# A change to a kernel

A Trainium2 kernel in raw Bass. Each change is traced through the code before it is run; then its result is given, and at the end why.

## The inputs

The reference program's inputs, by name, type and shape:

~~~text
x: float32 [4, 1024, 512]
cond_2048: float32 [4, 1024]
cond_1024: float32 [4, 512]
L0_cond_norm1_g: float32 [512]
L0_cond_norm1_b: float32 [512]
L0_cond_norm2_g: float32 [512]
L0_cond_norm2_b: float32 [512]
L0_cond_Wx: float32 [1024, 512]
L0_cond_bx: float32 [1024]
L0_cond_Wz: float32 [1024, 512]
L0_cond_bz: float32 [1024]
L0_cond_Wf: float32 [512, 1024]
L0_cond_bf: float32 [512]
L0_cond_Wada: float32 [1536, 1024]
L0_cond_bada: float32 [1536]
L0_cond_Wc1: float32 [1024, 1024]
L0_cond_bc1: float32 [1024]
L0_cond_Wc2: float32 [1024, 1024]
L0_cond_bc2: float32 [1024]
L0_cond_Wdbc1: float32 [96, 1024]
L0_cond_Wdt1: float32 [1024, 64]
L0_cond_bdt1: float32 [1024]
L0_cond_Alog1: float32 [1024, 16]
L0_cond_Dp1: float32 [1024]
L0_cond_Wdbc2: float32 [96, 1024]
L0_cond_Wdt2: float32 [1024, 64]
L0_cond_bdt2: float32 [1024]
L0_cond_Alog2: float32 [1024, 16]
L0_cond_Dp2: float32 [1024]
~~~

## The kernel

This version passes the check below. Parts that the changes do not touch are left out, as marked.

~~~python
import math
import concourse.bass as bass
from concourse import mybir
from contextlib import ExitStack
fp32 = mybir.dt.float32
ALU = mybir.AluOpType
ACT = mybir.ActivationFunctionType
B, S, D, E, N, R = 4, 1024, 512, 1024, 16, 64
P = 128
TC = 512
NC = B * S // TC
DT = D // P
ET = E // P
KE = E // P
TB = TC // P
RD = R + 2 * N
LOW = -40.0
EPS = 1e-5
PA, PBZ, PZD, PDP, PBX, NP_ = 0, N, N + 1, N + 2, N + 3, N + 4
NU = 2 * B * ET
def setup_kernel(nc, t, scratch):
    with ExitStack() as ctx:
        def sb(name, shape):
            return ctx.enter_context(nc.sbuf_tensor(name, shape, fp32))
        def sem(name):
            return ctx.enter_context(nc.semaphore(name))
        ident, par = t["ident"], t["par_sb"]
        xn2 = sb("xn2", [P, NC * TB, D])
        wada = xn2[:, 0:24, :].rearrange("p a d -> p (a d)").rearrange("p (k m) -> p k m", k=KE)
        rows = xn2[0:B, 24:31, :]
        wz = sb("wz", [P, KE, D + 1])
        gs = sb("gs", [P, B, 2, D])
        wct = sb("wct", [P, 2, KE, P])
        wcz = sb("wcz", [P, 2, D])
        wczt = sb("wczt", [P, 2, D])
        xin = sb("xin", [P, 2, TB, D])
# ... lines 37 to 43 stand in the diff
        cols = sb("cols", [P, 2, DT])
        bz = sb("bz", [P, KE, 1])
        dbias = sb("dbias", [RD, 2])
        st = sb("st", [P, TB, 6])
        mv = sb("mv", [P, TB, 2])
        ve = sb("ve", [P, TB])
        rs = sb("rs", [P, 2, TB])
        off = sb("off", [P, TB])
        mhalf = sb("mhalf", [P, TB])
        pad = sb("pad", [P, 1])
        ps = [ctx.enter_context(nc.psum_tensor(f"ps{i}", [P, TC], fp32)) for i in range(8)]
        c_in, wada_in, rows_in, fold_in, cols_in = (sem(n) for n in
                                                    ("c_in", "wada_in", "rows_in", "fold_in", "cols_in"))
        wz_in = [sem(f"wz_in{j}") for j in range(2)]
        bz_in, bz_ready = sem("bz_in"), sem("bz_ready")
        wct_in = [sem(f"wct_in{j}") for j in range(2)]
        id_ready, gs_out, gs_in = (sem(n) for n in ("id_ready", "gs_out", "gs_in"))
        cc_step, silu_ready, ada_mm, row_step, par_ready = (sem(n) for n in (
# ... lines 62 to 83 stand in the diff
        def xn_tile(c, d):
            return xn2[:, TB * c:TB * (c + 1), d * P:(d + 1) * P]
        NF = 2 * ET
        FA = 2
        NORM_AT = (5, 6, 8, 9, 10, 12, 13, 14)
        TURN_AT = (6, 7, 9, 10, 11, 13, 14, 15)
        FP = ET + 1
        @block.sync
        def _(sp):
# ... lines 93 to 102 left out
            def gain_round_trip():
                sp.wait_ge(row_step, 5)
                sp.dma_start(scratch["gs"], rows[:, 4:6, :]).then_inc(gs_out, 16)
                sp.wait_ge(gs_out, 16)
                sp.dma_start(gs[:].rearrange("p b m d -> p (b m d)"),
                             scratch["gs"].rearrange("b m d -> (b m d)").partition_broadcast(P)).then_inc(gs_in, 16)
            def store_tokens(c):
                sp.wait_ge(xnt_ready, DT * (c + 1))
                for d in range(DT):
                    sp.dma_start(scratch["xn"][c, :, d, :].rearrange("p (j t) -> p j t", j=TB),
                                 xn_tile(c, d)).then_inc(xnt_first[c] if c < 2 else xnt_out, 16)
# ... lines 114 to 131 stand in the diff
                sp.dma_start(dl[R:R + N, :], scratch["bc"][0, 0, 0:N, :]).then_inc(dl_in, 16)
                for i in range(BR):
                    sp.dma_start(bst[:, i, :], scratch["bc"][0, 0, POOLED[i], :].partition_broadcast(P)).then_inc(b_in[i], 16)
            for f in range(NF):
                if f >= 2:
# ... lines 137 to 140 left out
                if f in (1, 2):
                    half = slice((f - 1) * KE // 2, f * KE // 2)
                    sp.dma_start(wada[:, half, :], t["wadaT"][:, half, :]).then_inc(wada_in, 16)
                if f == FA + 1:
                    gain_round_trip()
# ... lines 146 to 152 stand in the diff
                    load_first_units()
                if f == FP + 4:
                    load_first_products()
                    for h in range(2):
                        sp.wait_ge(xnt_first[h], 16 * DT)
                        sp.dma_start(xn0[:, h], scratch["xn"][h]).then_inc(xn_in[h], 16)
            store_folded(NF - 3)
            store_tokens(NC - 1)
            for g in range(NF - 2, NF):
                store_folded(g)
            sp.wait_ge(proj_ready[1], 2)
# ... lines 164 to 176 stand in the diff
            pool.wait_ge(id_ready, 1)
            nc.gpsimd.affine_select(out=ident[:], in_=ident[:], compare_op=ALU.not_equal, fill=1.0, base=0,
                                    pattern=[[-1, P]], channel_multiplier=1).then_inc(id_ready, 1)
            pool.wait_ge(id_ready, 2)
            nc.gpsimd.memset(dl[R:KD, :], 1.0).then_inc(ones_ready, 1)
            pool.wait_ge(ones_ready, 1)
# ... lines 183 to 189 left out
            for c in range(NC):
# ... lines 191 to 199 left out
                for j in range(TB):
                    last = nc.gpsimd.tensor_tensor(xsk[:, j, :], xin[:, k, j, :], bfb[:], ALU.add)
                last.then_inc(xsk_ready, 1)
                pool.wait_ge(xsk_ready, c + 1)
                pool.dma_start(scratch["xs"][c], xsk[:]).then_inc(xsk_out, 16)
                if c + 2 < NC:
                    pool.wait_ge(n2_ready, TB * (c + 1))
                    pool.dma_start(xin[:, k], t["x"][c + 2]).then_inc(x_in[k], 16)
            pool.wait_ge(xsk_out, 16 * NC)
        @block.scalar
        def _(act):
# ... lines 211 to 219 left out
            nc.scalar.activation(cc[:], cc[:], ACT.Ln, bias=1.0).then_inc(cc_step, 1)
# ... lines 221 to 227 left out
            def transposed_tokens(c):
                for d in range(DT):
                    act.wait_ge(xnt_mm, DT * c + d + 1)
                    nc.scalar.activation(xn_tile(c, d), ps[7][:].rearrange("p (j t) -> p j t", j=TB), ACT.Identity,
                                         scale=cols[:, 0, d:d + 1], bias=cols[:, 1, d:d + 1]).then_inc(xnt_ready, 1)
            def normalised(c):
                act.wait_ge(off_ready, c + 1)
                if c == 0:
                    act.wait_ge(ada_mm, 3)
                for j in range(TB):
# ... lines 238 to 247 stand in the diff
                        act.wait_ge(wczt_mm, f - 1)
                    for h in range(2):
                        nc.scalar.activation(wcz[:, f % 2, h * TC // 2:(h + 1) * TC // 2], fold_bank(f, h)[:, 0:TC // 2],
                                             ACT.Copy).then_inc(wcz_ready, 1)
                    if f == 0:
                        act.wait_ge(fold_in, 32)
                    bcz = par[:, f // ET, f % ET, PBZ:PBZ + 1]
                    nc.scalar.activation(bcz, fold_bank(f, 1)[:, TC // 2:TC // 2 + 1], ACT.Identity,
                                         bias=bcz).then_inc(bcz_ready, 1)
                if f >= 1:
                    act.wait_ge(wczt_mm, f)
                    if f >= 3:
                        act.wait_ge(wcz_out[(f - 1) % 2], 16 * ((f - 1) // 2))
                    nc.scalar.activation(wczt[:, (f - 1) % 2, :], ps[3][:], ACT.Copy).then_inc(wczt_ready, 1)
                if f == ET:
                    nc.scalar.activation(wproj[:, 0].rearrange("p a r -> p (a r)"), ps[5][:, 0:DT * RD],
                                         ACT.Copy).then_inc(proj_ready[0], 1)
                    nc.scalar.activation(dbias[:, 0:1], ps[5][0:RD, DT * RD:DT * RD + 1],
                                         ACT.Copy).then_inc(proj_ready[0], 1)
# ... lines 267 to 277 stand in the diff
            nc.vector.tensor_scalar(cc[:], ct[:], LOW, None, ALU.max).then_inc(cc_step, 1)
            dve.wait_ge(cc_step, 4)
            nc.vector.tensor_tensor(ct[:], ct[:], cc[:], ALU.mult).then_inc(silu_ready, 1)
            dve.wait_ge(par_ready, 1)
            nc.vector.tensor_scalar(par[:, :, :, PA:PA + N].rearrange("p a e n -> p (a e) n"),
# ... lines 283 to 286 left out
            nc.vector.scalar_tensor_tensor(out=rows[:, 3, :], in0=ps[7][0:B, :], scalar=1.0, in1=rows[:, 3, :],
                                           op0=ALU.add, op1=ALU.add).then_inc(row_step, 1)
            nc.vector.tensor_tensor(rows[:, 2, :], ps[6][0:B, :], rows[:, 2, :], ALU.add).then_inc(row_step, 1)
# ... lines 290 to 293 left out
            nc.vector.tensor_tensor(rows[:, 5, :], rows[:, 1, :], rows[:, 2, :], ALU.add).then_inc(row_step, 1)
            dve.wait_ge(ada_mm, 3)
            nc.vector.tensor_tensor(rows[:, 6, :], ps[7][0:B, :], rows[:, 6, :], ALU.add).then_inc(row_step, 1)
            dve.wait_ge(gate_mm, 1)
            nc.vector.tensor_copy(t["gate_sb"][:].rearrange("p m b -> p (m b)"), ps[6][:, 0:DT * B]).then_inc(gate_ready, 1)
            dve.wait_ge(gs_in, 16)
            def normalise(c):
                b, k = c // 2, c % 2
                for half in range(2):
# ... lines 303 to 315 left out
                    nc.vector.tensor_scalar(ve[:], mv[:, :, 1], EPS, None, ALU.add).then_inc(ve_ready, 1)
                    if half == 0:
# ... lines 318 to 321 left out
                        for j in range(TB):
                            dve.wait_ge(n1_ready, TB * c + j + 1)
                            nc.vector.scalar_tensor_tensor(out=xin[:, k, j, :], in0=xin[:, k, j, :], scalar=rs[:, 0, j:j + 1],
                                                           in1=gs[:, b, 1, :], op0=ALU.mult, op1=ALU.add).then_inc(x1_ready, 1)
                    else:
# ... lines 327 to 329 left out
                        nc.vector.scalar_tensor_tensor(out=off[:], in0=mv[:, :, 0], scalar=-1.0, in1=rs[:, 1, :],
                                                       op0=ALU.mult, op1=ALU.mult).then_inc(off_ready, 1)
            for c in range(NC):
                normalise(c)
            dve.wait_ge(wczt_mm, NF)
            nc.vector.tensor_copy(wproj[:, 1].rearrange("p a r -> p (a r)"), ps[6][:, 0:DT * RD]).then_inc(proj_ready[1], 1)
            nc.vector.tensor_copy(dbias[:, 1:2], ps[6][0:RD, DT * RD:DT * RD + 1]).then_inc(proj_ready[1], 1)
            dve.wait_ge(proj_ready[1], 2)
            dve.wait_ge(bcz_ready, NF)
# ... lines 339 to 350 stand in the diff
                pe.wait_ge(silu_ready, 1)
                pe.wait_ge(wada_in, 32)
                for m in range(2):
                    for k in range(KE):
                        last = nc.tensor.matmul(ps[6 + m][0:B, :], ct[:, k * B:(k + 1) * B], wada[:, k, m * D:(m + 1) * D],
# ... lines 356 to 358 left out
                for k in range(KE):
                    last = nc.tensor.matmul(ps[7][0:B, :], ct[:, k * B:(k + 1) * B], wada[:, k, 2 * D:3 * D],
                                            start=(k == 0), stop=(k == KE - 1))
                last.then_inc(ada_mm, 1)
            def transposed(f):
# ... lines 364 to 367 left out
                for k in range(DT):
                    last = nc.tensor.matmul(ps[3][:, k * P:(k + 1) * P], wcz[:, f % 2, k * P:(k + 1) * P],
# ... lines 370 to 372 left out
                for k in range(DT):
                    nc.tensor.matmul(ps[5 + d][:, k * RD:(k + 1) * RD], wcz[:, f % 2, k * P:(k + 1) * P],
                                     wdbc[:, d, e, :], start=(e == 0 and k == 0), stop=(e == ET - 1),
                                     skip_group_check=True)
                pe.wait_ge(bcz_ready, f + 1)
                last = nc.tensor.matmul(ps[5 + d][0:RD, DT * RD:DT * RD + 1], wdbc[:, d, e, :],
# ... lines 379 to 381 left out
            def transpose_tokens(c, d):
                pe.wait_ge(n2_ready, TB * (c + 1))
                if c + d > 0:
                    pe.wait_ge(xnt_ready, DT * c + d)
                for j in range(TB):
# ... lines 387 to 397 stand in the diff
                if f == FA:
                    modulate()
                if f < NF:
                    pe.wait_ge(wct_in[f % 2], 16 * (f // 2 + 1))
                    if f >= 2:
                        pe.wait_ge(bcz_ready, f - 1)
                for k in range(KE):
                    if f == 0 and k % (KE // 2) == 0:
                        pe.wait_ge(wz_in[k // (KE // 2)], 16)
                    if f < NF:
                        nc.tensor.matmul(fold_bank(f, 0)[:, 0:TC // 2], wct[:, f % 2, k, :], wz[:, k, 0:TC // 2],
                                         start=(k == 0), stop=(k == KE - 1))
                        last = nc.tensor.matmul(fold_bank(f, 1)[:, 0:TC // 2 + 1], wct[:, f % 2, k, :],
                                                wz[:, k, TC // 2:TC + 1], start=(k == 0), stop=(k == KE - 1))
                        if k == KE - 1:
                            last.then_inc(fold_mm, 1)
                    if f in TURN_AT and k % 2 == 1:
                        transpose_tokens(TURN_AT.index(f), k // 2)
                if f >= 1:
                    transposed(f - 1)
                if f == FA:
                    pe.wait_ge(row_step, 5)
                    for m in range(DT):
                        last = nc.tensor.matmul(ps[6][:, m * B:(m + 1) * B], rows[:, 6, m * P:(m + 1) * P], ident[0:B, 0:B],
                                                start=True, stop=True, is_transpose=True, skip_group_check=True)
                    last.then_inc(gate_mm, 1)
                if f == 0:
                    pe.wait_ge(fold_in, 32)
                if FP <= f < FP + 2:
                    c = f - FP
# ... lines 428 to 439 stand in the diff
SPREAD = [n for n in range(N) if KINDS[n] == "E"]
SEQ = ET * N
HR = 5
LAG = 4
DR = 2
BR = 4
KD = R + N + 1
def kind(q):
    return KINDS[q % N]
def before(kinds, q):
    return sum(KINDS.count(x) * (q // N) + KINDS[:q % N].count(x) for x in kinds)
# ... lines 451 to 456 left out
def ssm_kernel(nc, t, scratch):
    with ExitStack() as ctx:
        def sb(name, shape):
            return ctx.enter_context(nc.sbuf_tensor(name, shape, fp32))
        def sem(name):
            return ctx.enter_context(nc.semaphore(name))
        ident, par = t["ident"], t["par_sb"]
        cres = sb("cres", [P, N, S])
        bst, dl, xn, wz, wdt = (t[n] for n in ("bst", "dl", "xn0", "wzs", "wdt"))
        hbuf = sb("hbuf", [P, HR, S])
        delta, du = (sb(n, [P, 2, S]) for n in ("delta", "du"))
        soft, ud, yrd, silu, ybuf, dec, dut = (sb(n, [P, S]) for n in (
            "soft", "ud", "yrd", "silu", "ybuf", "dec", "dut"))
        abuf = sb("abuf", [P, 2, S])
        bt = sb("bt", [P, 2, ET, N])
        diag = sb("diag", [P, len(SPREAD), ET, P])
        wf = sb("wf", [P, ET, D])
        wx = sb("wx", [P, D])
        skip, xres = (sb(n, [P, D]) for n in ("skip", "xres"))
        gate = t["gate_sb"]
        y = ctx.enter_context(nc.psum_tensor("y", [P, S], fp32))
        slot = [ctx.enter_context(nc.psum_tensor(f"slot{i}", [P, S], fp32)) for i in range(2)]
        mbw = ctx.enter_context(nc.psum_tensor("mb", [P, S], fp32))
        mb = [mbw[:, 0:TC], mbw[:, TC:S]]
        b_in, wdt_in, wz_in, xn_in, dl_in, ones_ready = (t[n] for n in (
            "b_in", "wdt_in", "wzs_in", "xn_in", "dl_in", "ones_ready"))
        c_in = [sem(f"c_in{n}") for n in range(N)]
        last_in = sem("last_in")
        rest_in, early_in, tile6_in = (sem(n) for n in ("rest_in", "early_in", "tile6_in"))
        wx_in, wf_in, yf_in, yp_in, si_in = (sem(n) for n in (
            "wx_in", "wf_in", "yf_in", "yp_in", "si_in"))
        y_out, yg_out, out_out, si_out = (sem(n) for n in ("y_out", "yg_out", "out_out", "si_out"))
        turned, bt_mm, dut_mm, scaled, bt_ready, dut_ready = (sem(n) for n in (
            "turned", "bt_mm", "dut_mm", "scaled", "bt_ready", "dut_ready"))
        dps_mm, z_mm, mx_mm, ytr_mm, ud_mm, summed, proj_mm = (sem(n) for n in (
            "dps_mm", "z_mm", "mx_mm", "ytr_mm", "ud_mm", "summed", "proj_mm"))
        soft_step, soft_ready, ud_ready, decay_ready, y_read, sig_step, sig_ready = (sem(n) for n in (
            "soft_step", "soft_ready", "ud_ready", "decay_ready", "y_read", "sig_step", "sig_ready"))
        delta_ready, du_ready, scanned, dve_prod, silu_ready, gated, proj_read = (sem(n) for n in (
            "delta_ready", "du_ready", "scanned", "dve_prod", "silu_ready", "gated", "proj_read"))
        pool_b, pool_prod = (sem(n) for n in ("pool_b", "pool_prod"))
        diag_ready = [sem(f"diag_ready{i}") for i in range(len(SPREAD))]
        xc_in, pj_in, dbc_mm, dbc_ready, dbc_out = (sem(n) for n in (
            "xc_in", "pj_in", "dbc_mm", "dbc_ready", "dbc_out"))
        block = ctx.enter_context(nc.Block())
        xc = wf[:, 0:DT, :]
        wproj = wf[:, DT:DT + 2, :].rearrange("p a d -> p (a d)")[:, 0:2 * DT * RD].rearrange(
            "p (a k r) -> p a k r", a=2, k=DT)
        dbias = wf[0:RD, DT:DT + 2, :].rearrange("p a d -> p (a d)")[:, 2 * DT * RD:2 * DT * RD + 2]
        dbc = wf[0:RD, DT + 2:DT + 4, :]
# ... lines 507 to 513 left out
        def half(h):
            return slice(h * TC, (h + 1) * TC)
        def gates(k):
            return k > 0 and backward(k - 1)
        def has_mx(k):
            return not gates(k) and k % (2 * ET) != 0
        def mx_index(k):
            return k // (2 * ET) * ET + (ET - 1 if backward(k) else k % ET - 1)
        def z_step(k):
            return 9 if gates(k) else 7
# ... lines 524 to 530 stand in the diff
            if kind(q) == "V":
                eng.wait_ge(dve_prod, before("V", q + 1))
            else:
                eng.wait_ge(scanned, q + 1)
        def wait_product(eng, q):
            if kind(q) == "V":
# ... lines 537 to 541 left out
        def gated_tile(e):
            if e < DT:
                return xn[:, e // 2, e % 2 * 2:e % 2 * 2 + 2, :].rearrange("p a t -> p (a t)")
# ... lines 545 to 553 left out
        def tail_bank(i):
# ... lines 555 to 559 left out
            return mb[j % 2]
# ... lines 561 to 563 left out
            else:
                eng.wait_ge(yp_in, 48 * (i + 1))
        @block.sync
        def _(sp):
            def load_wz(k):
                sp.dma_start(wz[:], scratch["wz"][wtile(k)]).then_inc(wz_in, 16)
# ... lines 570 to 577 stand in the diff
            def load_tokens(b, h):
                sp.dma_start(xn[:, h], scratch["xn"][2 * b + h]).then_inc(xn_in[h], 16)
            def load_b(i):
                q = POOLED[i]
                g = q // SEQ
                sp.dma_start(bst[:, i % BR, :],
                             scratch["bc"][g % 2, g // 2, q % N, :].partition_broadcast(P)).then_inc(b_in[i % BR], 16)
            def load_c(g, n):
                sp.dma_start(cres[:, n, :],
                             scratch["bc"][g % 2, g // 2, N + n, :].partition_broadcast(P)).then_inc(c_in[n], 16)
            def load_forward_y(k):
                if k < NU - 1 and projection_of(k) is not None:
# ... lines 590 to 595 left out
                sp.dma_start(ybuf[:], scratch["yf"][pair(k)]).then_inc(yf_in, 16)
            def load_outcome(i, landed):
                sp.dma_start(skip_tile(i), scratch["xs"][i // TB, :, i % TB, :]).then_inc(landed, 16)
                sp.dma_start(x_tile(i), t["xT"][i]).then_inc(landed, 16)
            def load_gated(i, landed):
                sp.dma_start(yp_tile(i), scratch["yg"][i // ET].rearrange("e p t -> p e t")[
                    :, :, i % ET * P:(i % ET + 1) * P]).then_inc(landed, 16)
            def store_gated(k):
                sp.wait_ge(gated, pair(k) + 1)
                sp.dma_start(scratch["yg"][k // (2 * ET), k % ET], ybuf[:]).then_inc(yg_out, 16)
            def store_result(i):
                sp.wait_ge(proj_read, i + 1)
                sp.dma_start(t["out"][i], x_tile(i)).then_inc(out_out, 16)
            def load_last_gated(e):
                k = NU - ET + e
# ... lines 611 to 624 stand in the diff
                block_before = projection_of(k - 1) if k > 0 else None
                for c in range(N):
                    q = N * k + c
                    if q >= 2 and kind(q - 2) in "VP" and before("VP", q - 2) + BR < len(POOLED):
                        sp.wait_ge(scanned, q - 1)
# ... lines 630 to 647 stand in the diff
                        if k + 2 < NU:
                            load_wdt(k + 2)
                    if c == 0 and backward(k) and e == ET - 1 and k + 1 < NU:
                        for h in range(2):
                            sp.wait_ge(z_mm, 2 * k + h + 1)
# ... lines 653 to 670 left out
                    if k == NU - 1 and c >= ET:
                        wait_product(sp, q - ET)
                        sp.dma_start(skip_tile(TAIL + c - ET), scratch["xs"][NC - 2 + (c - ET) // TB, :, c % TB, :]).then_inc(rest_in, 16)
# ... lines 674 to 678 left out
                    if c == 5 and k > 0 and not backward(k - 1):
                        sp.wait_ge(y_read, k)
                        sp.dma_start(scratch["yf"][pair(k - 1)], yrd[:]).then_inc(y_out, 16)
                    if c == 5 and k > 0 and has_mx(k - 1) and not backward(k - 1):
                        sp.wait_ge(silu_ready, 2 * mx_index(k - 1) + 2)
                        sp.dma_start(scratch["si"][pair(k - 1)], silu[:]).then_inc(si_out, 16)
# ... lines 685 to 687 left out
                    if c == 6 and block_before is not None:
                        store_result(block_before)
                    if c == 10 and gates(k):
                        store_gated(k - 1)
                        if backward(k):
                            sp.wait_ge(si_out, 16 * (ET - 1) * (b + 1))
                            sp.dma_start(silu[:], scratch["si"][pair(k)]).then_inc(si_in, 16)
                    if c == 11 and block_now is not None and k < NU - 1:
# ... lines 696 to 698 left out
                    if c == 13 and block_now is not None and k < NU - 1:
# ... lines 700 to 714 left out
        def _(pe):
            def delta_product(k):
                pe.wait_ge(wdt_in[k % 2], 16 * (k // 2 + 1))
                pe.wait_ge(dl_in, 48 * (k // ET + 1))
                for h in range(2):
                    if k >= 2 and has_mx(k - 2):
                        pe.wait_ge(silu_ready, 2 * mx_index(k - 2) + h + 1)
                    elif k >= 2 and dbc_job(k - 2) is not None:
                        pe.wait_ge(dbc_ready, 2 * dbc_job(k - 2) + h + 1)
                    elif k >= 2 and h == 0 and projection_of(k - 2) is not None:
# ... lines 725 to 727 left out
                    nc.tensor.matmul(mb[h], wdt[:, k % 2, :], dl[:, half(h)], start=True, stop=True).then_inc(dps_mm, 1)
            def z_part(k, h, ks):
                if 0 in ks:
                    pe.wait_ge(xn_in[h], 16 * (k // (2 * ET) + 1))
# ... lines 732 to 736 left out
                for i in ks:
                    last = nc.tensor.matmul(z_bank(k, h), wz[:, i * P:(i + 1) * P], xn[:, h, i, :],
# ... lines 739 to 741 left out
            def mx_part(k, h, ks):
# ... lines 743 to 745 left out
                for i in ks:
                    last = nc.tensor.matmul(mb[h], wx[:, i * P:(i + 1) * P], xn[:, h, i, :],
# ... lines 748 to 775 left out
            def spread_inflow(q):
                pe.wait_ge(dut_ready, 2 * (q // N) + 2)
                i = SPREAD.index(q % N)
# ... lines 779 to 785 left out
            def turn_b(g):
                bank = mb[0] if g > 0 else slot[1]
                if g > 0:
                    pe.wait_ge(du_ready, 2 * ET * g + 1)
                pe.wait_ge(dl_in, 48 * (g + 1))
                for j in range(ET):
                    last = nc.tensor.matmul(bank[:, j * N:(j + 1) * N], dl[R:R + N, j * P:(j + 1) * P],
                                            ident[R:R + N, R:R + N], start=True, stop=True, is_transpose=True)
                last.then_inc(bt_mm, 1)
            def turn_du(k, h):
# ... lines 796 to 798 left out
                for j in range(TB):
                    last = nc.tensor.matmul(mb[h][:, j * P:(j + 1) * P],
# ... lines 801 to 803 left out
            def transpose_y(k):
                pe.wait_ge(y_read, k + 1)
                pe.wait_ge(yf_in, 16 * (pair(k) + 1))
                for h in range(2):
# ... lines 808 to 815 left out
                    bank = mb[h] if k < NU - 1 else slot[0][:, half(h)]
                    for j in range(TB):
                        nc.tensor.matmul(bank[:, j * P:(j + 1) * P], yrd[:, (TB * h + j) * P:(TB * h + j + 1) * P],
                                         ident[:], start=(j == 0), stop=False, is_transpose=True, skip_group_check=True)
                    for j in range(TB):
                        last = nc.tensor.matmul(bank[:, j * P:(j + 1) * P], ybuf[:, (TB * h + j) * P:(TB * h + j + 1) * P],
# ... lines 822 to 833 stand in the diff
                for m in range(DT):
                    nc.tensor.matmul(bank[:, m * P:(m + 1) * P], wf[:, e, m * P:(m + 1) * P], tokens,
                                     start=(e == 0 and m == 0), stop=False, skip_group_check=True)
            def add_skip(i, bank):
                for m in range(DT):
                    last = nc.tensor.matmul(bank[:, m * P:(m + 1) * P], skip_tile(i)[:, m * P:(m + 1) * P], ident[:],
                                            start=False, stop=True, is_transpose=True, skip_group_check=True)
                last.then_inc(proj_mm, 1)
            def project(i, bank, es):
                if 0 in es:
                    wait_loaded(pe, i)
                    pe.wait_ge(wf_in, 16)
                for e in es:
                    project_tile(bank, e, yp_tile(i)[:, e, :])
                if ET - 1 in es:
                    add_skip(i, bank)
# ... lines 850 to 871 left out
            pe.wait_ge(ones_ready, 1)
# ... lines 873 to 878 left out
            for k in range(NU):
                e, zs = k % ET, z_step(k)
                new_b = (k + 1) % ET == 0
                for c in range(N):
# ... lines 883 to 895 left out
                    if c == 0 and k > 0 and dbc_job(k - 1) is not None:
                        pe.wait_ge(dut_ready, 2 * k + 2)
                        make_dbc(dbc_job(k - 1), 1)
                    if c == 0 and k > 0 and projection_of(k - 1) is not None:
                        project(projection_of(k - 1), mb[0], range(ET // 2, ET))
# ... lines 901 to 913 left out
                    if c == 15 and dbc_job(k) is not None:
                        pe.wait_ge(dut_ready, 2 * (k + 1) + 1)
                        make_dbc(dbc_job(k), 0)
                    if c == 15 and projection_of(k) is not None and k + 1 < NU:
                        pe.wait_ge(dut_ready, 2 * (k + 1) + 1)
                        project(projection_of(k), mb[0], range(0, ET // 2))
                    if k == NU - 1 and c == 1:
                        pe.wait_ge(dut_ready, 2 * NU)
                    if k == NU - 1 and 1 <= c <= 4:
                        project(projection_of(k), mb[1], range(2 * (c - 1), 2 * c))
# ... lines 924 to 939 left out
        def _(act):
# ... lines 941 to 950 left out
            def softplus_end(k):
                act.wait_ge(soft_step, 2 * k + 2)
                nc.scalar.activation(soft[:], soft[:], ACT.Ln, bias=1.0).then_inc(soft_ready, 1)
            def skip_half(k, h):
# ... lines 955 to 958 left out
                nc.scalar.activation(ud[:, half(h)], z_bank(k, h), ACT.Identity, scale=par[:, f // ET, f % ET, PDP:PDP + 1],
                                     bias=par[:, f // ET, f % ET, PZD:PZD + 1]).then_inc(ud_ready, 1)
            def sigmoid_half(k, h):
                i = 2 * mx_index(k) + h
                act.wait_ge(mx_mm, i + 1)
                nc.scalar.activation(soft[:, half(h)], mb[h], ACT.Relu,
                                     bias=par[:, 0, k % ET, PBX:PBX + 1]).then_inc(sig_step, 1)
# ... lines 966 to 968 left out
                nc.scalar.activation(soft[:, half(h)], soft[:, half(h)], ACT.Ln, scale=math.exp(-LOW),
                                     bias=1.0).then_inc(sig_step, 1)
# ... lines 971 to 989 left out
            def copy_bt(g):
                act.wait_ge(bt_mm, g + 1)
                bank = mb[0] if g > 0 else slot[1]
                nc.scalar.activation(bt[:, g % 2].rearrange("p e n -> p (e n)"), bank[:, 0:ET * N],
# ... lines 994 to 1001 left out
                last.then_inc(diag_ready[i], 1)
            def copy_dut(k, h):
                act.wait_ge(dut_mm, 2 * k + h + 1)
                if k > 0:
                    act.wait_ge(turned, before("AE", (k - 1) * N + SPREAD[-1] + 1))
# ... lines 1007 to 1017 stand in the diff
            copy_bt(0)
            make_diagonal(0, 0)
            for h in range(2):
                skip_half(0, h)
            for h in range(2):
                copy_dut(0, h)
            make_diagonal(0, 1)
            for k in range(NU):
                f, zs = wtile(k), z_step(k)
                new_b = (k + 1) % ET == 0
                for c in range(N):
# ... lines 1029 to 1052 left out
                    if c in (0, 1) and k > 0 and dbc_job(k - 1) is not None:
                        evict_dbc(dbc_job(k - 1), c)
# ... lines 1055 to 1073 left out
        def _(pool):
            def inflow(i):
                q = POOLED[i]
                k = q // N
                pool.wait_ge(b_in[i % BR], 16 * (i // BR + 1))
                pool.wait_ge(du_ready, 2 * k + 2)
                nc.gpsimd.tensor_tensor(bst[:, i % BR, :], bst[:, i % BR, :], du[:, k % 2, :], ALU.mult).then_inc(pool_b, 1)
# ... lines 1081 to 1097 left out
        def _(dve):
            def finish_delta(k):
# ... lines 1100 to 1102 left out
                nc.vector.scalar_tensor_tensor(out=delta[:, k % 2, :], in0=mbw[:], scalar=0.0, in1=soft[:],
                                               op0=ALU.max, op1=ALU.add).then_inc(delta_ready, 1)
            def inflow_half(k, h):
# ... lines 1106 to 1111 left out
                nc.vector.scalar_tensor_tensor(out=du[:, k % 2, half(h)], in0=z_bank(k, h),
                                               scalar=par[:, f // ET, f % ET, PBZ:PBZ + 1],
                                               in1=delta[:, k % 2, half(h)], op0=ALU.add, op1=ALU.mult).then_inc(du_ready, 1)
            def silu_half(k, h):
# ... lines 1116 to 1120 left out
                nc.vector.scalar_tensor_tensor(out=silu[:, half(h)], in0=mb[h],
                                               scalar=par[:, 1, k % ET, PBX:PBX + 1],
                                               in1=soft[:, half(h)], op0=ALU.add, op1=ALU.mult).then_inc(silu_ready, 1)
            def gate_y(k):
# ... lines 1125 to 1129 left out
                bank = mbw if k < NU - 1 else slot[0]
                dve.wait_ge(ytr_mm, 2 * pair(k) + 2)
                nc.vector.tensor_tensor(ybuf[:], bank[:], silu[:], ALU.mult).then_inc(gated, 1)
            def finish_result(i, bank):
                for m in range(DT):
                    last = nc.vector.scalar_tensor_tensor(
                        out=x_tile(i)[:, m * P:(m + 1) * P], in0=bank[:, m * P:(m + 1) * P],
                        scalar=gate[:, m, i // ET:i // ET + 1], in1=x_tile(i)[:, m * P:(m + 1) * P],
                        op0=ALU.mult, op1=ALU.add)
                last.then_inc(proj_read, 1)
            def read_projection(i, bank):
                dve.wait_ge(proj_mm, i + 1)
                wait_loaded(dve, i)
                finish_result(i, bank)
# ... lines 1144 to 1146 left out
            for k in range(NU):
                zs = z_step(k)
                step = -1 if backward(k) else 1
                for c in range(N):
# ... lines 1151 to 1155 left out
                    else:
                        dve.wait_ge(pool_b, before("VP", q + 1))
                        decays, inflows = slot[q % 2], bst[:, before("VP", q) % BR, :]
# ... lines 1159 to 1161 left out
                    nc.vector.tensor_tensor_scan(h[:, ::step], decays[:, ::step], inflows[:, ::step], 0.0,
                                                 ALU.mult, ALU.add).then_inc(scanned, 1)
                    if c == 1 and k > 0 and projection_of(k - 1) is not None:
                        read_projection(projection_of(k - 1), mb[0])
# ... lines 1166 to 1175 left out
                    if c == 5 and k == NU - 1:
                        read_projection(projection_of(k), mb[1])
# ... lines 1178 to 1188 left out
def build(nc, t):
    with ExitStack() as ctx:
        scratch = {
            "gs": nc.dram_tensor("gs_s", (B, 2, D), fp32).ap(),
            "wz": nc.dram_tensor("wz_s", (2 * ET, P, D), fp32).ap(),
            "xn": nc.dram_tensor("xn_s", (NC, P, DT, TC), fp32).ap(),
            "dl": nc.dram_tensor("dl_s", (2, NC, R, TC), fp32).ap(),
            "bc": nc.dram_tensor("bc_s", (2, B, 2 * N, S), fp32).ap(),
            "xs": nc.dram_tensor("xs_s", (NC, P, TB, D), fp32).ap(),
            "yf": nc.dram_tensor("yf_s", (B * ET, P, S), fp32).ap(),
            "si": nc.dram_tensor("si_s", (B * ET, P, S), fp32).ap(),
            "yg": nc.dram_tensor("yg_s", (B, ET, P, S), fp32).ap(),
            "wproj": nc.dram_tensor("wproj_s", (P, 2 * DT * RD), fp32).ap(),
            "dbias": nc.dram_tensor("dbias_s", (RD, 2), fp32).ap(),
        }
        t["ident"] = ctx.enter_context(nc.sbuf_tensor("ident", [P, P], fp32))
        t["par_sb"] = ctx.enter_context(nc.sbuf_tensor("par", [P, 2, ET, NP_], fp32))
# ... lines 1206 to 1214 stand in the diff
def kernel(**inputs):
    import numpy as np
    import concourse.bacc as bacc
    from concourse.bass_utils import run_bass_kernel_spmd
    a = {k.replace("L0_cond_", ""): np.asarray(v) for k, v in inputs.items()}
# ... lines 1220 to 1222 left out
    xc = x.reshape(NC, TB, P, D).transpose(0, 2, 1, 3)
    par = np.concatenate([np.concatenate([
        tiles(a[f"Alog{d}"]),
        *(tiles(a[n].reshape(E, 1)) for n in (f"bc{d}", f"bc{d}", f"Dp{d}", "bx"))], axis=2)[:, None]
        for d in (1, 2)], axis=1)
    arrays = {
        "x": np.concatenate([xc, xc[:2]]),
# ... lines 1230 to 1237 left out
        "wdtT": np.concatenate([np.concatenate([
            a[f"Wdt{d}"].reshape(ET, P, R).transpose(0, 2, 1), np.zeros((ET, N, P), np.float32),
# ... lines 1240 to 1256 left out
~~~

## The check

Each version is built for the chip and then run in the instruction-level simulator with its race detector on. The run must end, and the outputs must be finite and agree with the reference within bounds. A version can fail by a data race, a semaphore race, a deadlock, NaN or inf, wrong values, a read of memory that it has not written, or a refusal by the build. The simulator fills memory that was never written with NaN and refuses most reads of bytes that still belong to an earlier tile. The race detector takes semaphore waits and drains, with what follows from them, as order. Queue order serves between TensorE's matmuls and transposes, except in the row-tile case below; on another engine it does not order a compute instruction's write after an earlier compute instruction's read, whatever the distance. It also counts as data races, when nothing orders them, two engines on one PSUM bank and 32-partition quadrant, reads included; two matmuls from different row tiles of one tiling mode into one bank and quadrant; and two Pool instructions in which different Q7 cores both read or both write the same 16 partitions, the cores being counted from each operand's start partition. A wait on an engine's compute instruction covers its earlier compute instructions. Most reads of SBUF or PSUM bytes last written under another tensor's name are refused, padding included.

## Change 1, to the kernel above

~~~diff
--- before.py
+++ after.py
@@ -37,7 +37,7 @@
         xsk = sb("xsk", [P, TB, D])
         wdbc = sb("wdbc", [P, 2, KE, RD])
         wproj = sb("wproj", [P, 2, DT, RD])
-        dbo = sb("dbo", [RD, 2, TC])
+        dbo = sb("dbo", [RD, TC])
         bfb = sb("bfb", [P, D])
         ct = sb("ct", [P, KE * B])
         cc = sb("cc", [P, KE * B])
@@ -62,22 +62,20 @@
             "cc_step", "silu_ready", "ada_mm", "row_step", "par_ready"))
         fold_mm, wcz_ready, bcz_ready, wczt_mm, wczt_ready = (sem(n) for n in (
             "fold_mm", "wcz_ready", "bcz_ready", "wczt_mm", "wczt_ready"))
-        wcz_out = [sem(f"wcz_out{j}") for j in range(2)]
         x_in = [sem(f"x_in{j}") for j in range(2)]
         stats_step, ve_ready, rs_ready, gain_ready, n1_ready, x1_ready, xsk_ready, n2_ready, xsk_out = (
             sem(n) for n in ("stats_step", "ve_ready", "rs_ready", "gain_ready", "n1_ready", "x1_ready",
                              "xsk_ready", "n2_ready", "xsk_out"))
         gate_mm, gate_ready = sem("gate_mm"), sem("gate_ready")
-        off_ready, wproj_out = sem("off_ready"), sem("wproj_out")
+        off_ready = sem("off_ready")
         wdt_in, wz0_in, xn_in, dl_in, b_in, ones_ready = (t[n] for n in (
             "wdt_in", "wzs_in", "xn_in", "dl_in", "b_in", "ones_ready"))
         wz0, wdt, dl, bst, xn0 = (t[n] for n in ("wzs", "wdt", "dl", "bst", "xn0"))
         xnt_mm, xnt_ready = sem("xnt_mm"), sem("xnt_ready")
-        dbc_mm, dbo_ready, proj_ready = ([sem(f"{n}{d}") for d in range(2)] for n in (
-            "dbc_mm", "dbo_ready", "proj_ready"))
-        xnt_out = sem("xnt_out")
+        dbc_mm, dbo_ready, dbo_out = (sem(n) for n in ("dbc_mm", "dbo_ready", "dbo_out"))
+        proj_ready = [sem(f"proj_ready{d}") for d in range(2)]
+        xnt_out, wproj_out, wcz_out = (t[n] for n in ("xnt_out", "wproj_out", "wcz_out"))
         xnt_first = [sem(f"xnt_first{c}") for c in range(2)]
-        dbo_out = [sem(f"dbo_out{j}") for j in range(2)]
         block = ctx.enter_context(nc.Block())
         def fold_bank(f, h):
             return ps[(0, 4)[h] if f % 2 == 0 else (1, 2)[h]]
@@ -114,18 +112,17 @@
             def store_folded(g):
                 sp.wait_ge(wczt_ready, g + 1)
                 sp.dma_start(scratch["wz"][g], wczt[:, g % 2, :]).then_inc(wcz_out[g % 2], 16)
-            def store_projection(d, c):
-                sp.wait_ge(dbo_ready[d], c + 1)
-                sp.dma_start(scratch["dl"][d, c], dbo[0:R, d, :]).then_inc(dbo_out[d], 16)
-                sp.dma_start(scratch["bc"][d, c // 2, :, c % 2 * TC:(c % 2 + 1) * TC],
-                             dbo[R:RD, d, :]).then_inc(dbo_out[d], 16)
+            def store_projection(c):
+                sp.wait_ge(dbo_ready, c + 1)
+                sp.dma_start(scratch["dl"][0, c], dbo[0:R, :]).then_inc(dbo_out, 16)
+                sp.dma_start(scratch["bc"][0, 0, :, c * TC:(c + 1) * TC], dbo[R:RD, :]).then_inc(dbo_out, 16)
             def load_first_units():
                 sp.wait_ge(wcz_out[0], 16)
                 sp.dma_start(wz0[:], scratch["wz"][0]).then_inc(wz0_in, 16)
                 for k in range(2):
                     sp.dma_start(wdt[:, k, :], t["wdtT"][k]).then_inc(wdt_in[k], 16)
             def load_first_products():
-                sp.wait_ge(dbo_out[0], 64)
+                sp.wait_ge(dbo_out, 64)
                 sp.wait_ge(ones_ready, 1)
                 for h in range(2):
                     sp.dma_start(dl[0:R, h * TC:(h + 1) * TC], scratch["dl"][0, h]).then_inc(dl_in, 16)
@@ -146,7 +143,7 @@
                 if f - 1 in TURN_AT:
                     store_tokens(TURN_AT.index(f - 1))
                 if FP + 1 <= f < FP + 3:
-                    store_projection(0, f - FP - 1)
+                    store_projection(f - FP - 1)
                 if f >= 3:
                     store_folded(f - 3)
                 if f == 4:
@@ -164,13 +161,7 @@
             sp.wait_ge(proj_ready[0], 2)
             sp.dma_start(scratch["wproj"], wproj[:].rearrange("p a k r -> p (a k r)")).then_inc(wproj_out, 16)
             sp.dma_start(scratch["dbias"], dbias[:]).then_inc(wproj_out, 16)
-            for c in range(2):
-                store_projection(1, c)
-            for j in range(2):
-                sp.wait_ge(wcz_out[j], 16 * NF // 2)
-            sp.wait_ge(dbo_out[1], 64)
-            sp.wait_ge(wproj_out, 32)
-            sp.wait_ge(xnt_out, 16 * DT * (NC - 2))
+            sp.wait_ge(dbo_out, 64)
         @block.gpsimd
         def _(pool):
             nc.gpsimd.memset(ident[:], 0.0).then_inc(id_ready, 1)
@@ -238,10 +229,10 @@
                     nc.scalar.activation(xn2[:, TB * c + j, :], xin[:, c % 2, j, :], ACT.Identity, scale=rs[:, 1, j:j + 1],
                                          bias=off[:, j:j + 1]).then_inc(n2_ready, 1)
             for f in range(NF + 1):
+                if f in TURN_AT:
+                    transposed_tokens(TURN_AT.index(f))
                 if f in NORM_AT:
                     normalised(NORM_AT.index(f))
-                if f in TURN_AT:
-                    transposed_tokens(TURN_AT.index(f))
                 if f < NF:
                     act.wait_ge(fold_mm, f + 1)
                     if f >= 2:
@@ -267,11 +258,11 @@
                     act.wait_ge(proj_ready[0], 2)
                 if FP <= f < FP + 2:
                     c = f - FP
-                    act.wait_ge(dbc_mm[0], c + 1)
+                    act.wait_ge(dbc_mm, c + 1)
                     if c >= 1:
-                        act.wait_ge(dbo_out[0], 32 * c)
-                    nc.scalar.activation(dbo[:, 0, :], ps[5][0:RD, :], ACT.Identity,
-                                         bias=dbias[:, 0:1]).then_inc(dbo_ready[0], 1)
+                        act.wait_ge(dbo_out, 32 * c)
+                    nc.scalar.activation(dbo[:], ps[5][0:RD, :], ACT.Identity,
+                                         bias=dbias[:, 0:1]).then_inc(dbo_ready, 1)
         @block.vector
         def _(dve):
             dve.wait_ge(c_in, 16)
@@ -339,12 +330,6 @@
             nc.vector.tensor_scalar(par[:, 0, :, PBX], par[:, 0, :, PBX], -LOW, None, ALU.add).then_inc(par_ready, 1)
             nc.vector.tensor_tensor(par[:, :, :, PZD], par[:, :, :, PBZ], par[:, :, :, PDP],
                                     ALU.mult).then_inc(par_ready, 1)
-            for c in range(2):
-                dve.wait_ge(dbc_mm[1], c + 1)
-                if c >= 1:
-                    dve.wait_ge(dbo_out[1], 32 * c)
-                nc.vector.tensor_scalar(dbo[:, 1, :], ps[c % 2][0:RD, :], dbias[:, 1:2], None,
-                                        ALU.add).then_inc(dbo_ready[1], 1)
         @block.tensor
         def _(pe):
             def modulate():
@@ -387,11 +372,11 @@
                     last = nc.tensor.matmul(ps[7][:, j * P:(j + 1) * P], xn2[:, TB * c + j, d * P:(d + 1) * P],
                                             ident[:], start=True, stop=True, is_transpose=True)
                 last.then_inc(xnt_mm, 1)
-            def project(d, c, bank):
+            def project(c):
                 for k in range(DT):
-                    last = nc.tensor.matmul(bank[0:RD, :], wproj[:, d, k, :], xn_tile(c, k),
+                    last = nc.tensor.matmul(ps[5][0:RD, :], wproj[:, 0, k, :], xn_tile(c, k),
                                             start=(k == 0), stop=(k == DT - 1))
-                last.then_inc(dbc_mm[d], 1)
+                last.then_inc(dbc_mm, 1)
             pe.wait_ge(bz_ready, 1)
             pe.wait_ge(id_ready, 2)
             for f in range(NF + 1):
@@ -428,12 +413,8 @@
                     pe.wait_ge(proj_ready[0], 2)
                     pe.wait_ge(xnt_ready, DT * (c + 1))
                     if c >= 1:
-                        pe.wait_ge(dbo_ready[0], c)
-                    project(0, c, ps[5])
-            pe.wait_ge(bcz_ready, NF)
-            pe.wait_ge(proj_ready[1], 2)
-            for c in range(2):
-                project(1, c, ps[c % 2])
+                        pe.wait_ge(dbo_ready, c)
+                    project(c)
 KINDS = "EVAVEVAPAVAPAPAV"
 SCALE_STEPS = {0: ((2, 0), (2, 1)), 3: ((6, 0),), 5: ((6, 1),), 6: ((8, 0),), 7: ((8, 1),), 8: ((10, 0),),
                9: ((10, 1),), 10: ((12, 0),), 11: ((12, 1),), 12: ((14, 0),), 13: ((14, 1),)}
@@ -524,7 +505,11 @@
         def projection_of(k):
             return (k // (2 * ET) - 1) * ET + k % ET if gates(k) and k >= 2 * ET else None
         def dbc_job(k):
-            return k - ET - 1 if ET < k < ET + 1 + NC - 2 else None
+            if k == 0:
+                return 0
+            return k - ET if ET < k < ET + 1 + NC - 2 else None
+        def dbc_part(j, i):
+            return (1, i) if j == 0 else (i, j + 1)
         def z_bank(k, h):
             return mb[h] if k > 0 else y[:, half(h)]
         def wait_scanned_out(eng, q):
@@ -570,8 +555,8 @@
             def load_wdt(k):
                 sp.dma_start(wdt[:, k % 2, :], t["wdtT"][wtile(k)]).then_inc(wdt_in[k % 2], 16)
             def load_dl(g):
-                if g >= 2:
-                    sp.wait_ge(dbc_out, 128 * (g // 2))
+                if g >= 1:
+                    sp.wait_ge(dbc_out, 64 * (2 * (g // 2) + 1))
                 for h in range(2):
                     sp.dma_start(dl[0:R, half(h)], scratch["dl"][g % 2, g // 2 * 2 + h]).then_inc(dl_in, 16)
                 sp.dma_start(dl[R:R + N, :], scratch["bc"][g % 2, g // 2, 0:N, :]).then_inc(dl_in, 16)
@@ -611,14 +596,18 @@
                 sp.wait_ge(yg_out, 16 * (pair(k) + 1))
                 sp.dma_start(gated_tile(e), scratch["yg"][B - 1, e]).then_inc(early_in if e < ET - 2 else tile6_in, 16)
             def store_dbc(j):
-                c = j + 2
-                for d in range(2):
-                    sp.wait_ge(dbc_ready, 2 * j + d + 1)
-                    sp.dma_start(scratch["dl"][d, c], dbc[0:R, d, :]).then_inc(dbc_out, 16)
+                for i in range(2):
+                    d, c = dbc_part(j, i)
+                    sp.wait_ge(dbc_ready, 2 * j + i + 1)
+                    sp.dma_start(scratch["dl"][d, c], dbc[0:R, i, :]).then_inc(dbc_out, 16)
                     sp.dma_start(scratch["bc"][d, c // 2, :, c % 2 * TC:(c % 2 + 1) * TC],
-                                 dbc[R:RD, d, :]).then_inc(dbc_out, 16)
+                                 dbc[R:RD, i, :]).then_inc(dbc_out, 16)
             for n in range(3):
                 load_c(0, n)
+            for j in range(2):
+                sp.wait_ge(t["wcz_out"][j], 16 * ET)
+            sp.wait_ge(t["wproj_out"], 32)
+            sp.wait_ge(t["xnt_out"], 16 * DT * (NC - 2))
             for k in range(NU):
                 b, e = k // (2 * ET), k % ET
                 block_now = projection_of(k)
@@ -630,18 +619,17 @@
                         load_b(before("VP", q - 2) + BR)
                     if k == 0 and c + 3 < N:
                         load_c(0, c + 3)
-                    if k == ET and c == 0:
+                    if k == 0 and c == 3:
                         sp.dma_start(wproj.rearrange("p a k r -> p (a k r)"), scratch["wproj"]).then_inc(pj_in, 16)
                         sp.dma_start(dbias, scratch["dbias"]).then_inc(pj_in, 16)
                     if k == 2 * ET and c == 0:
-                        sp.wait_ge(dbc_out, 64 * (NC - 2))
+                        sp.wait_ge(dbc_out, 64 * (NC - 1))
                         sp.dma_start(wf[:], t["wfT"].rearrange("e p d -> p e d")).then_inc(wf_in, 16)
                     if c == 5 and k > 0 and dbc_job(k - 1) is not None:
                         store_dbc(dbc_job(k - 1))
-                    if c == 7 and dbc_job(k) is not None:
-                        if dbc_job(k) > 0:
-                            sp.wait_ge(dbc_mm, 2 * dbc_job(k))
-                        sp.dma_start(xc, scratch["xn"][dbc_job(k) + 2]).then_inc(xc_in, 16)
+                    if c == 7 and k > 0 and dbc_job(k) is not None:
+                        sp.wait_ge(dbc_mm, 2 * dbc_job(k))
+                        sp.dma_start(xc, scratch["xn"][dbc_job(k) + 1]).then_inc(xc_in, 16)
                     if c == 0 and k + 1 < NU:
                         sp.wait_ge(z_mm, 2 * k + 2)
                         load_wz(k + 1)
@@ -822,12 +810,15 @@
                                                 ident[:], start=False, stop=(j == TB - 1), is_transpose=True,
                                                 skip_group_check=True)
                     last.then_inc(ytr_mm, 1)
-            def make_dbc(j, d):
-                if d == 0:
-                    pe.wait_ge(xc_in, 16 * (j + 1))
+            def make_dbc(j, part):
+                d = dbc_part(j, part)[0]
+                tokens = xn[:, part] if j == 0 else xc
+                if part == 0:
+                    if j > 0:
+                        pe.wait_ge(xc_in, 16 * j)
                     pe.wait_ge(pj_in, 32)
                 for i in range(DT):
-                    last = nc.tensor.matmul(mb[d][0:RD, :], wproj[:, d, i, :], xc[:, i, :],
+                    last = nc.tensor.matmul(mb[part][0:RD, :], wproj[:, d, i, :], tokens[:, i, :],
                                             start=(i == 0), stop=(i == DT - 1))
                 last.then_inc(dbc_mm, 1)
             def project_tile(bank, e, tokens):
@@ -1007,11 +998,12 @@
                 if k > 0:
                     act.wait_ge(scaled, 2 * KINDS.count("A") * k - 1 + h)
                 nc.scalar.activation(dut[:, half(h)], mb[h], ACT.Copy).then_inc(dut_ready, 1)
-            def evict_dbc(j, d):
-                act.wait_ge(dbc_mm, 2 * j + d + 1)
+            def evict_dbc(j, part):
+                d = dbc_part(j, part)[0]
+                act.wait_ge(dbc_mm, 2 * j + part + 1)
                 if j > 0:
                     act.wait_ge(dbc_out, 64 * j)
-                nc.scalar.activation(dbc[:, d, :], mb[d][0:RD, :], ACT.Identity,
+                nc.scalar.activation(dbc[:, part, :], mb[part][0:RD, :], ACT.Identity,
                                      bias=dbias[:, d:d + 1]).then_inc(dbc_ready, 1)
             softplus_start(0)
             softplus_end(0)
@@ -1206,9 +1198,9 @@
         for name, shape in (("xn0", [P, 2, DT, TC]), ("bst", [P, BR, S]), ("dl", [KD, S]),
                             ("wzs", [P, D]), ("wdt", [KD, 2, P]), ("gate_sb", [P, DT, B])):
             t[name] = ctx.enter_context(nc.sbuf_tensor(name, shape, fp32))
-        for name in ("dl_in", "ones_ready", "wzs_in"):
+        for name in ("dl_in", "ones_ready", "wzs_in", "xnt_out", "wproj_out"):
             t[name] = ctx.enter_context(nc.semaphore(name))
-        for name, count in (("b_in", BR), ("wdt_in", 2), ("xn_in", 2)):
+        for name, count in (("b_in", BR), ("wdt_in", 2), ("xn_in", 2), ("wcz_out", 2)):
             t[name] = [ctx.enter_context(nc.semaphore(f"{name}{i}")) for i in range(count)]
         setup_kernel(nc, t, scratch)
         ssm_kernel(nc, t, scratch)
~~~

### Trace

**Step 1. The diff in order.**
- `dbo` shrinks from `[RD, 2, TC]` to `[RD, TC]`.
- `wcz_out`, `wproj_out` and `xnt_out` move into `t`. `dbc_mm`, `dbo_ready` and `dbo_out` become single semaphores.
- `store_projection` loses its direction. SP's setup tail keeps only `sp.wait_ge(dbo_out, 64)`.
- ACT in setup runs `transposed_tokens` before `normalised`.
- The direction-1 projection of chunks 0 and 1 leaves DVE and PE (banks `ps[0]`, `ps[1]`).
- `dbc_job` gains job 0 at k=0; later jobs are `k - ET`. `dbc_part` is new.
- `load_dl` waits on new counts. `store_dbc`, `make_dbc` and `evict_dbc` use part numbers.
- The `wcz_out`, `wproj_out` and `xnt_out` waits reappear in the second kernel's SP, after three `load_c`. The `wproj` load moves to k=0, c=3.

**Step 2. Job numbering.** NC=8, ET=8, NU=64. `ET < k < ET + 1 + NC - 2` gives k=9..14, so jobs 1..6. `dbc_part(j, i)` gives `(i, j + 1)`, which is chunks 2..7. Job 0 gives (1,0) and (1,1). That is 7 jobs at 64 each, and `64 * (NC - 1)` = 448 agrees. `xc_in`: job 1 is the first load, and `16 * j` = 16 agrees. Before the `xc` load for job 1, `dbc_mm` >= 2 means job 0 is done; for job 6 it is 12.

**Step 3. `load_dl` counts.** g=1 waits 64 (job 0: dl[1,0], dl[1,1], bc[1,0]). g=2 and 3 wait 192 (jobs 0..2, chunks 2 and 3). g=6 and 7 wait 448. Job 0 is stored at k=1, c=5, and group 1 begins at k=8, so no circular wait is visible. The call site of `load_dl` is left out. The counts match the data.

**Step 4. Does job 0 read what is there?** `tokens = xn[:, part]` is chunk `part`, loaded in setup under `xn0`, and `xn_in` has been waited for by PE's z work of unit 0. `wproj` and `dbias` are waited for through `pj_in` 32; ACT gets the bias after `dbc_mm`. The output `mb[part][0:RD, :]` is 96×512 in one bank. `delta_product(2)` finds `has_mx(0)` false because 0 % 16 == 0, then `dbc_job(0) = 0` and waits `dbc_ready` >= h+1, so the bank is drained before reuse. Every call site tests `dbc_job(...) is not None`, so job 0 is not mistaken for none.

**Step 5. ACT's swapped order.** At f=5 `normalised(0)` runs. At f=6 `transposed_tokens(0)` and then `normalised(1)`. The last are `normalised(7)` at f=14 and the turn of chunk 7 at f=15. Each turn still follows its own normalisation by at least one f: pairs 5/6, 6/7, 8/9, 9/10, 10/11, 12/13, 13/14, 14/15. PE needs `n2_ready` of c only, so no cycle appears.

**Step 6. Relocated wait values.** NF=16, so each `wcz_out[j]` gets 8 stores, 128 = `16 * ET`. `wproj_out` 32 is two DMAs. `xnt_out` 16·4·6 = 384 agrees. The values are sound; what remains is who waits.

**Step 7. What memory is still being read when setup ends?** In setup the last stores are read from `xn2`, `wczt`, `wproj`, `dbias`. Those tensors are released at the end of `setup_kernel`, and the second kernel allocates over them. Byte offsets per partition from the common base, setup:
- `xn2` 0–65536; `wz` 16416 more, to 81952; `gs` to 98336; `wct` to 106528; `wcz` to 110624; `wczt` to 114720; `xin` to 131104; `xsk` to 139296; `wdbc` to 145440; `wproj` 145440–148512.

Second kernel:
- `cres` 0–65536; `hbuf` to 86016; `delta` to 94208; `du` to 102400; `soft` 106496; `ud` 110592; `yrd` 114688; `silu` 118784; `ybuf` 122880; `dec` 126976; `dut` 131072; `abuf` 139264; `bt` 140288; `diag` 140288–148480 (SPREAD has two entries, at n=0 and 4); `wf` from 148480.

**Step 8. `xn2` against `cres`.** The three early `load_c(0, n)` write 0–12288, the bytes of chunks 0 and 1. Their stores were waited for by `sp.wait_ge(xnt_first[h], 16 * DT)`. `load_c(0, 3)` and later follow the new waits. Ordered.

**Step 9. `wczt` against `yrd`.** `yrd` is the y of a finished unit, which needs all sixteen `c_in` of unit 0; those with n>=3 are issued by SP after the `wcz_out` waits. The 32 bytes that reach into `silu` are written in unit 1 at the earliest. Ordered through SP.

**Step 10. `wproj` against `diag`.** Is there an early write? `diag[:, 1]` is 144384–148480, and `wproj` overlaps it from 145440 to 148480. ACT runs `make_diagonal(0, 0)`, `skip_half`, `copy_dut`, `make_diagonal(0, 1)` ahead of its unit loop. The body is partly left out, but it ends in `last.then_inc(diag_ready[i], 1)`, and two calls for group 0 name i=0 and i=1, so the second one fills `diag[:, 1]`.

What orders that write after the DMA `sp.dma_start(scratch["wproj"], wproj[:]...)`? The only wait for its completion is `sp.wait_ge(t["wproj_out"], 32)`, on SP in the second kernel. ACT's chain ahead of the loop is `copy_bt(0)` on `bt_mm`, `copy_dut(0, h)` on `dut_mm`, and behind them `du_ready`, `z_mm`, `delta_ready`. Their inputs `wdt_in`, `dl_in`, `xn_in`, `wzs_in` are raised by DMAs of setup's `load_first_units`, `load_first_products` and the `xn0` loads, all issued ahead of the `wproj` store. Nothing SP issues after the wait feeds ACT here.

**Step 11. Could the end of setup order it?** The last SP wait is `dbo_out` 64, from earlier DMAs. The Trainium skill, on its DMA page, gives the full completion increment as the ordering an author has. An engine barrier at the block's end covers issue of the DMA, not its SBUF read. The deleted `sp.wait_ge(wproj_out, 32)` in setup was what covered it. The order is missing.

**Step 12. The remaining overlap.** `dbias` lies after `cc`, within `wf`'s first rows, which are written only by SP's `xc` load at k=9, after the wait.

**Step 13. Weighing.** Counts, job numbers and PSUM reuse hold. The fault expected is a data race between the `wproj` store's SBUF read and ACT's early `diag` write, unordered on every schedule. Values would probably come out right since the store is short. The one reservation is that the allocator's stacked placement and the block's exit are not printed.

Verdict before the run: it fails with a data race (chance of passing: 17 in 100).

### Result

The version failed with a data race.

~~~text
RaceCondition: Single-core race (core 0)
WRITE(diag) without proper synchronization with prior op READ(wproj) that updates wproj_out to 16, but this WRITE only waited on wproj_out >= 0. The prior op is SDMA packets on HWDGE queue of SP (qSPDynamicHW) engines 0,1,2,3,4,5,6,7,8,9,10,11,12,13,14,15 (#96 on engine 0).
Prior Instruction I-197 :  SP DMACopy wait:S[proj_ready0]>=2 out=[dt.float32@wproj_s_set:[[768, 128], [1, 768]]] in=[dt.float32@wproj_set:[[768, 128], [1, 768]]] queue=qSPDynamicHW mode=Copy oob_is_err=True cce_op=AluOpType.bypass single_packet=False ant_dge_precooked=True  update:S[wproj_out]+=16
Current Instruction I-23442 : ACT Activation out=[dt.float32@diag_set+1280:[[2048, 128], [1, 128]]] in=[dt.float32@ident_set:[[128, 128], [1, 128]], 0, dt.float32@bt_set+36:[[256, 128], [1, 1]], 0] func=ActivationFunctionType.Copy 
~~~

## Trying a fix

Step 10 found this: I-197 is the `wproj` store; I-23442 writes `diag` from element 1280, bytes 145408–145920, over `wproj` from 145440, with `wproj_out` >= 0. ACT needs the full 32 before `make_diagonal(0, 1)`; waiting there leaves SP's setup tail shortened.

~~~diff
--- before.py
+++ after.py
@@ -1014,4 +1014,5 @@
             for h in range(2):
                 copy_dut(0, h)
+            act.wait_ge(t["wproj_out"], 32)
             make_diagonal(0, 1)
             for k in range(NU):
~~~

Both increments of `wproj_out` come from DMAs that SP issues in setup, so 32 means that both reads have ended, and ACT's wait needs nothing from the second kernel: no deadlock. `diag[:, 0]` ends at 144384, below `wproj`; `wf` stays behind SP's wait. The remaining risk is a fault this race hid, in job 0's bank reuse, the left-out call site of `load_dl`, or the overlap of `wczt` with `yrd`; the printed counts favour a pass. Chance of passing: 86 in 100.

The patched version passed the check.

The run confirms that the missing order was ACT's: one wait for 32 ahead of `make_diagonal(0, 1)` lets the version pass. It cures the fault and leaves the change's other lines alone. ACT gives up its freedom to run ahead of both stores there, the `dbias` one included, as they share `wproj_out`. The patched version was not run on a chip. The pass also covers the risks in the forecast; no printed line calls for another mend.

## Why change 1 failed

The deciding rule is from the Trainium skill's DMA page: the ordering an author has is the full completion semaphore. Before the change, SP's `sp.wait_ge(wproj_out, 32)` in setup's tail protected these bytes. Moved into the second kernel, it holds only what SP issues afterwards and what waits for that. On a chip a late store would put `diag` values into `scratch["wproj"]`. ACT has much to do first, so whether it would happen is unclear (not run).

The trace in hindsight. The forecast was right. Step 10 decided it, after step 7's offsets. Steps 2, 3, 6 and 7 recount correctly. Step 10 leaned on the left-out body of `make_diagonal` and on a partly unprinted chain; the message settles the write. Step 13's doubt about stacked placement is settled too, since the two tensors do overlap. Step 12 is false in "only by SP's `xc` load at k=9": that load is repeated at k=10 to 14, and the `wf` load at k=16 writes the same rows. All of these follow SP's wait, so its conclusion stands. Step 11's claim about the block's end was a guess, as the exit is unprinted; the report agrees that it did not cover the DMA's read. Step 13's "Values would probably come out right" was not shown by the run. Step 9's order for `wczt` rests partly on left-out lines; the patched version's pass agrees with it.

To carry over. When a completion wait for a store moves out of the phase that owns its source buffer, add up which later tensors reuse those bytes, and check every engine that writes them, not only the engine that now waits.
